# Encoder stage: the row-tile generator's PSUM rotation is widened from two bank pairs to three, sharing the third pair with the convolution, and its waits are reworked

A Trainium2 kernel in raw Bass, reviewed for correctness before it was run.

## The reference

~~~python
import numpy as np
import jax
import jax.numpy as jnp
def _softmax(x, axis=-1):
    return jax.nn.softmax(x, axis=axis)
def _gelu(x):
    return jax.nn.gelu(x, approximate=True)
def _silu(x):
    return jax.nn.silu(x)
def _sigmoid(x):
    return jax.nn.sigmoid(x)
def _layernorm(x, axis=-1, eps=1e-5):
    m = jnp.mean(x, axis=axis, keepdims=True)
    v = jnp.var(x, axis=axis, keepdims=True)
    return (x - m) / jnp.sqrt(v + eps)
def _scatter_add(tgt, idx, src, axis=0):
    return tgt.at[idx].add(src)
def _segment_sum(src, seg, n):
    return jax.ops.segment_sum(src, seg, n)
kernel_name = 'mk_conv_preact_d1_conv_nchw64_f793cb'
def setup_inputs(seed: int = 0):
    np.random.seed(seed)
    _w = jnp.asarray
    def _rec_inputs():
        import jax
        import jax.numpy as jnp
        _gk = jax.random.key(seed)
        x = -0.0002091 + 1 * jax.random.normal(jax.random.fold_in(_gk, 1), (8, 64, 224, 224), jnp.float32)
        return x
    x = _rec_inputs()
    def _L0_conv_setup():
        import jax, jax.numpy as jnp
        import numpy as np
        B, C, H, W = (8, 64, 224, 224)
        C3 = 3 * C
        DEC_LO = [-0.07576571478927333, -0.02963552764599851, 0.49761866763201545, 0.8037387518059161, 0.29785779560527736, -0.09921954357684722, -0.012603967262037833, 0.0322231006040427]
        DEC_HI = [-0.0322231006040427, -0.012603967262037833, 0.09921954357684722, 0.29785779560527736, -0.8037387518059161, 0.49761866763201545, 0.02963552764599851, -0.07576571478927333]
        _MX = [0, 0, 6, 0, 0, 1, 1, 4, 5, 1, 3, 0, 0, 0, 3, 2]
        _MY = [0, 1, 0, 5, 2, 0, 2, 0, 0, 6, 0, 4, 6, 3, 5, 2]
        _S = H // 7
        def _dct_filter(h, w, mapper_x, mapper_y, channel):
            cp = channel // len(mapper_x)
            def basis(u, n):
                b = np.cos(np.pi * u * (np.arange(n) + 0.5) / n) / np.sqrt(n)
                return b * np.sqrt(2.0) if u != 0 else b
            filt = np.zeros((channel, h, w), np.float32)
            for i, (u, v) in enumerate(zip(mapper_x, mapper_y)):
                filt[i * cp:(i + 1) * cp] = np.outer(basis(u, h), basis(v, w))
            return jnp.asarray(filt)
        DCT_LOW = _dct_filter(H, W, [u * _S for u in _MX], [v * _S for v in _MY], C)
        DCT_HIGH = _dct_filter(H, W, [u * _S for u in _MX], [v * _S for v in _MY], C3)
        def _circ(x, filt, dil, axis):
            return sum((fk * jnp.roll(x, -k * dil, axis=axis) for k, fk in enumerate(filt)))
        def _swt2_level3(a):
            for dil in (1, 2):
                a = _circ(_circ(a, DEC_LO, dil, 1), DEC_LO, dil, 2)
            d = 4
            aL = _circ(a, DEC_LO, d, 1)
            aH = _circ(a, DEC_HI, d, 1)
            cA = _circ(aL, DEC_LO, d, 2)
            cH = _circ(aL, DEC_HI, d, 2)
            cV = _circ(aH, DEC_LO, d, 2)
            cD = _circ(aH, DEC_HI, d, 2)
            return (cA, cH, cV, cD)
        def conv3x3(x, w, b):
            y = jax.lax.conv_general_dilated(x, w, (1, 1), ((1, 1), (1, 1)), dimension_numbers=('NCHW', 'OIHW', 'NCHW'))
            return y + b[None, :, None, None]
        def conv1x1(x, w, b):
            return jnp.einsum('oc,nchw->nohw', w, x) + b[None, :, None, None]
        def _attention(x, dctw, Wd, bd, Wa, ba, W1, W2):
            y = jnp.sum(conv1x1(x, Wd, bd) * dctw[None], axis=(2, 3))
            scale = jax.nn.sigmoid(jax.nn.relu(y @ W1.T) @ W2.T)
            return conv1x1(x, Wa, ba) * scale[:, :, None, None]
        key = jax.random.key(seed)
        ks = jax.random.split(key, 17)
        def nrm(k, shape, scale=1.0):
            return (jax.random.normal(k, shape) * scale).astype(jnp.float32)
        return {'x': nrm(ks[0], (B, C, H, W)), 'W_id': nrm(ks[1], (C, C, 3, 3), 1 / np.sqrt(C * 9)), 'b_id': nrm(ks[2], (C,), 0.01), 'W_dl': nrm(ks[3], (C, C), 1 / np.sqrt(C)), 'b_dl': nrm(ks[4], (C,), 0.01), 'W_al': nrm(ks[5], (C, C), 1 / np.sqrt(C)), 'b_al': nrm(ks[6], (C,), 0.01), 'W1_low': nrm(ks[7], (C // 16, C), 1 / np.sqrt(C)), 'W2_low': nrm(ks[8], (C, C // 16), 1 / np.sqrt(C // 16)), 'W_dh': nrm(ks[9], (C3, C3), 1 / np.sqrt(C3)), 'b_dh': nrm(ks[10], (C3,), 0.01), 'W_ah': nrm(ks[11], (C3, C3), 1 / np.sqrt(C3)), 'b_ah': nrm(ks[12], (C3,), 0.01), 'W1_high': nrm(ks[13], (C3 // 16, C3), 1 / np.sqrt(C3)), 'W2_high': nrm(ks[14], (C3, C3 // 16), 1 / np.sqrt(C3 // 16)), 'W_enc': nrm(ks[15], (C, 4 * C, 3, 3), 1 / np.sqrt(4 * C * 9)), 'b_enc': nrm(ks[16], (C,), 0.01)}
    _L0_conv_all = _L0_conv_setup()
    _L0_conv_in = {k: v for k, v in _L0_conv_all.items() if k in ('W_id', 'b_id', 'W_dl', 'b_dl', 'W_al', 'b_al', 'W1_low', 'W2_low', 'W_dh', 'b_dh', 'W_ah', 'b_ah', 'W1_high', 'W2_high', 'W_enc', 'b_enc', )}
    del _L0_conv_all
    return {
        "x": x,
        "L0_conv_W_id": _L0_conv_in["W_id"],
        "L0_conv_b_id": _L0_conv_in["b_id"],
        "L0_conv_W_dl": _L0_conv_in["W_dl"],
        "L0_conv_b_dl": _L0_conv_in["b_dl"],
        "L0_conv_W_al": _L0_conv_in["W_al"],
        "L0_conv_b_al": _L0_conv_in["b_al"],
        "L0_conv_W1_low": _L0_conv_in["W1_low"],
        "L0_conv_W2_low": _L0_conv_in["W2_low"],
        "L0_conv_W_dh": _L0_conv_in["W_dh"],
        "L0_conv_b_dh": _L0_conv_in["b_dh"],
        "L0_conv_W_ah": _L0_conv_in["W_ah"],
        "L0_conv_b_ah": _L0_conv_in["b_ah"],
        "L0_conv_W1_high": _L0_conv_in["W1_high"],
        "L0_conv_W2_high": _L0_conv_in["W2_high"],
        "L0_conv_W_enc": _L0_conv_in["W_enc"],
        "L0_conv_b_enc": _L0_conv_in["b_enc"],
    }
def reference(x, L0_conv_W_id, L0_conv_b_id, L0_conv_W_dl, L0_conv_b_dl, L0_conv_W_al, L0_conv_b_al, L0_conv_W1_low, L0_conv_W2_low, L0_conv_W_dh, L0_conv_b_dh, L0_conv_W_ah, L0_conv_b_ah, L0_conv_W1_high, L0_conv_W2_high, L0_conv_W_enc, L0_conv_b_enc):
    import jax
    import jax.numpy as jnp
    def _L0_conv_ref(x, W_id, b_id, W_dl, b_dl, W_al, b_al, W1_low, W2_low, W_dh, b_dh, W_ah, b_ah, W1_high, W2_high, W_enc, b_enc):
        import jax, jax.numpy as jnp
        import numpy as np
        B, C, H, W = (8, 64, 224, 224)
        C3 = 3 * C
        DEC_LO = [-0.07576571478927333, -0.02963552764599851, 0.49761866763201545, 0.8037387518059161, 0.29785779560527736, -0.09921954357684722, -0.012603967262037833, 0.0322231006040427]
        DEC_HI = [-0.0322231006040427, -0.012603967262037833, 0.09921954357684722, 0.29785779560527736, -0.8037387518059161, 0.49761866763201545, 0.02963552764599851, -0.07576571478927333]
        _MX = [0, 0, 6, 0, 0, 1, 1, 4, 5, 1, 3, 0, 0, 0, 3, 2]
        _MY = [0, 1, 0, 5, 2, 0, 2, 0, 0, 6, 0, 4, 6, 3, 5, 2]
        _S = H // 7
        def _dct_filter(h, w, mapper_x, mapper_y, channel):
            cp = channel // len(mapper_x)
            def basis(u, n):
                b = np.cos(np.pi * u * (np.arange(n) + 0.5) / n) / np.sqrt(n)
                return b * np.sqrt(2.0) if u != 0 else b
            filt = np.zeros((channel, h, w), np.float32)
            for i, (u, v) in enumerate(zip(mapper_x, mapper_y)):
                filt[i * cp:(i + 1) * cp] = np.outer(basis(u, h), basis(v, w))
            return jnp.asarray(filt)
        DCT_LOW = _dct_filter(H, W, [u * _S for u in _MX], [v * _S for v in _MY], C)
        DCT_HIGH = _dct_filter(H, W, [u * _S for u in _MX], [v * _S for v in _MY], C3)
        def _circ(x, filt, dil, axis):
            return sum((fk * jnp.roll(x, -k * dil, axis=axis) for k, fk in enumerate(filt)))
        def _swt2_level3(a):
            for dil in (1, 2):
                a = _circ(_circ(a, DEC_LO, dil, 1), DEC_LO, dil, 2)
            d = 4
            aL = _circ(a, DEC_LO, d, 1)
            aH = _circ(a, DEC_HI, d, 1)
            cA = _circ(aL, DEC_LO, d, 2)
            cH = _circ(aL, DEC_HI, d, 2)
            cV = _circ(aH, DEC_LO, d, 2)
            cD = _circ(aH, DEC_HI, d, 2)
            return (cA, cH, cV, cD)
        def conv3x3(x, w, b):
            y = jax.lax.conv_general_dilated(x, w, (1, 1), ((1, 1), (1, 1)), dimension_numbers=('NCHW', 'OIHW', 'NCHW'))
            return y + b[None, :, None, None]
        def conv1x1(x, w, b):
            return jnp.einsum('oc,nchw->nohw', w, x) + b[None, :, None, None]
        def _attention(x, dctw, Wd, bd, Wa, ba, W1, W2):
            y = jnp.sum(conv1x1(x, Wd, bd) * dctw[None], axis=(2, 3))
            scale = jax.nn.sigmoid(jax.nn.relu(y @ W1.T) @ W2.T)
            return conv1x1(x, Wa, ba) * scale[:, :, None, None]
        res = conv3x3(x, W_id, b_id)
        cA, cH, cV, cD = _swt2_level3(x[0])
        cA_t = cA[None]
        high = jnp.stack([cH, cV, cD], axis=1).reshape(1, C3, H, W)
        low_att = _attention(cA_t, DCT_LOW, W_dl, b_dl, W_al, b_al, W1_low, W2_low)
        high_att = _attention(high, DCT_HIGH, W_dh, b_dh, W_ah, b_ah, W1_high, W2_high)
        dmt = jnp.concatenate([low_att, high_att], axis=1)
        out = jax.nn.leaky_relu(conv3x3(dmt, W_enc, b_enc), 0.01)
        return out + res
    def _gn(v, G=32, eps=1e-5):
        B_, C_, H_, W_ = v.shape
        g = v.reshape(B_, G, C_ // G, H_, W_)
        m = jnp.mean(g, axis=(2, 3, 4), keepdims=True)
        s = jnp.var(g, axis=(2, 3, 4), keepdims=True)
        return ((g - m) / jnp.sqrt(s + eps)).reshape(v.shape)
    def _ln_c(v, eps=1e-6):
        m = jnp.mean(v, axis=1, keepdims=True)
        s = jnp.var(v, axis=1, keepdims=True)
        return (v - m) / jnp.sqrt(s + eps)
    def _ln_t(v, eps=1e-5):
        m = jnp.mean(v, axis=-1, keepdims=True)
        s = jnp.var(v, axis=-1, keepdims=True)
        return (v - m) / jnp.sqrt(s + eps)
    def _to_tokens(v):
        B_, C_, H_, W_ = v.shape
        return v.reshape(B_, C_, H_ * W_).transpose(0, 2, 1)
    def _from_tokens(t, like):
        B_, C_, H_, W_ = like.shape
        return t.transpose(0, 2, 1).reshape(B_, C_, H_, W_)
    x = x + _L0_conv_ref(_gn(x), L0_conv_W_id, L0_conv_b_id, L0_conv_W_dl, L0_conv_b_dl, L0_conv_W_al, L0_conv_b_al, L0_conv_W1_low, L0_conv_W2_low, L0_conv_W_dh, L0_conv_b_dh, L0_conv_W_ah, L0_conv_b_ah, L0_conv_W1_high, L0_conv_W2_high, L0_conv_W_enc, L0_conv_b_enc)
    return x
_drawn_inputs = setup_inputs
def setup_inputs(seed=0):
    import zlib
    import numpy as np
    out = dict(_drawn_inputs(seed))
    spreads = {}
    factors = {'L0_conv_b_id': 8.0,
     'L0_conv_b_dl': 5.556,
     'L0_conv_b_al': 29.269,
     'L0_conv_b_ah': 27.209,
     'L0_conv_b_enc': 8.0}
    for name, (base, spread) in spreads.items():
        noise = np.random.default_rng([zlib.crc32(name.encode()), seed]).standard_normal(out[name].shape)
        drawn = base * np.exp(spread * noise) if base else spread * noise
        out[name] = jnp.asarray(drawn.astype(out[name].dtype))
    for name, factor in factors.items():
        out[name] = (out[name] * factor).astype(out[name].dtype)
    return out
~~~

## The kernel before

This version passed the check below.

Parts that the change does not touch are left out, as marked.

~~~python
from contextlib import ExitStack
import numpy as np
import concourse.bass as bass
from concourse import mybir
ALU = mybir.AluOpType
ACT = mybir.ActivationFunctionType
AX = mybir.AxisListType
F32 = mybir.dt.float32
F16 = mybir.dt.float16
B, C, H, W = 8, 64, 224, 224
HW = H * W
G = 32
P = 128
HALF = H // 2
EPS = 1e-5
TAPS = 9
WP = W + 2
R = 8
NB = HALF // R
RH = R + 2
NT = 2 * W
XS = 6
NREC = HALF // 2
LB = B - 1
CR = 8
NCH = HALF // CR
PER = CR // 2
ER = 8
NE = H // ER
EH = ER + 2
CH = 4
NTILE = W // 4
NI = 6
NODES = [0.0, 0.75, -0.75, 1.5, -1.5]
STEP = 0.75
VW = NI * NTILE
MN = CH * NTILE
EN = ER * W // 2
KEPT = HALF - 7 * (1 + 2 + 4)
CG = 8
NGR = C // CG
HR = HALF
GS = 2 * CG * HALF
SX = CR * W
ROWS = HR * P
DEC_LO = [-0.07576571478927333, -0.02963552764599851, 0.49761866763201545, 0.8037387518059161,
          0.29785779560527736, -0.09921954357684722, -0.012603967262037833, 0.0322231006040427]
DEC_HI = [-0.0322231006040427, -0.012603967262037833, 0.09921954357684722, 0.29785779560527736,
          -0.8037387518059161, 0.49761866763201545, 0.02963552764599851, -0.07576571478927333]
MX = [0, 0, 6, 0, 0, 1, 1, 4, 5, 1, 3, 0, 0, 0, 3, 2]
MY = [0, 1, 0, 5, 2, 0, 2, 0, 0, 6, 0, 4, 6, 3, 5, 2]
NK = len(MX)
NF = 7
SUM_L = float(np.sum(DEC_LO) ** 3)
SUM_H = float(np.sum(DEC_LO) ** 2 * np.sum(DEC_HI))
NG = 2 * NF
NS1 = 2 * H + NG
SUBBAND = [1, 2, 3]
# ... lines 59 to 125 left out
def conv_preact(nc, t, out):
    x = t["x"]
    scratch = nc.dram_tensor("row_filtered", (2, HALF, H, P), F32, kind="Internal").ap()
    with ExitStack() as top:
        def sb(stack, name, shape, dt=F32):
            return stack.enter_context(nc.sbuf_tensor(name, shape, dt))
        def sem(stack, name):
            return stack.enter_context(nc.semaphore(name))
        ps = top.enter_context(nc.psum_tensor("ps", [P, 8, 512], F32))
# ... lines 135 to 147 left out
        with ExitStack() as mid:
# ... lines 149 to 197 left out
            encoder(nc, x, t, scratch, rows_out, step_in, ps, psum, sb, sem, weff, u32, b32, bn, inside, e_max, einv, b_id, early, e_map, mv_all,
                    fw, s_in, s_hl, halo_hl, d_even, ab, bw, records7, scale_row, bias_row)
        main(nc, x, out, psum, sb, sem, early, e_map, partner, mv_all, norm_all, w_hi, w_lo, w_max)
def normalise(engine, signal, count, v, scale_row, bias_row):
    if v.shape[2] == 1:
        vs, vb = [v.rearrange(p, s=2) for p in ("w h r (s c) -> w (h r s) c", "w h r (s c) -> w (h r) (s c)")]
    elif v.shape[2] == CH:
        vs, vb = v.rearrange("w h r (s c) -> w (h r s) c", s=2), v.rearrange("w h r e -> w (h r) e")
    else:
        vs, vb = v.rearrange("w h r (s c) -> w h (r s) c", s=2), v
    scale, bias = scale_row[0:HALF, :].unsqueeze(1), bias_row[0:HALF, :, :].rearrange("w s c -> w (s c)").unsqueeze(1)
# ... lines 209 to 213 left out
def before_maps(nc, x, t, scratch, psum, sb, sem, rows, rows_out, step_in, xg, pool_of, spot, u_sum, mv, names, c3, partner, fw, halo, s_in,
                s_hl, halo_hl, shared, spare, w_hi, w_lo, w_max, b_id, scale_row, bias_row, norm_all, u32, b32, even, inside, e_max, einv):
    with ExitStack() as s1:
# ... lines 217 to 301 left out
        CUT = (0, 6 * C, 9 * C)
        LAST = 3
        def part(k):
            return k // 2, k % 2
        def place(n):
            return (n % 8, 8) if n < LAST * C else (n % 4, 4)
        measured_in = [range(0, 5), range(5, 12), range(12, 16), ()]
        FIRST = 24
        after = {"mean": 3, "variance": 9, "project": 15, "weigh": 23, "squeeze": 29, "excite": 33, "bias": 39,
                 "weights0": 45, "weights1": 49, "weights2": 53, "weights3": 57}
        stage_at = {n: s for s, n in after.items()}
        small, low_bank = psum[7], psum[6]
        with nc.Block() as block:
            @block.sync
            def _(sp):
# ... lines 317 to 321 left out
                def write(k):
# ... lines 323 to 326 left out
                    if k == 2:
                        first = FIRST
                        sp.dma_start(scratch[wc, :, 0:FIRST, :].rearrange("w r e -> w (r e)"),
                                     rows[hh][:, 0:FIRST, :, :].rearrange("w r s c -> w (r s c)")).then_inc(rows_first, 16)
                    sp.dma_start(scratch[wc, :, HR * hh + first:HR * hh + HR, :].rearrange("w r e -> w (r e)"),
                                 rows[hh][:, first:HR, :, :].rearrange("w r s c -> w (r s c)")).then_inc(rows_out[hh], 16)
# ... lines 333 to 376 left out
            def _(pe):
# ... lines 378 to 422 left out
                def bias():
                    pe.wait_ge(was_ready, 6)
                    for n in range(2):
                        cols = slice(CUT[n], CUT[n + 1])
                        o = psum[6 + n][0:1, 0:CUT[n + 1] - CUT[n]]
                        pe.matmul(o, bs[0:C, 0:1], c3["enc_low"][:, cols], start=True, stop=False)
                        for g in range(2):
                            mm = pe.matmul(o, bs[:, 1 + g:2 + g], c3["enc_high"][:, g, cols], start=False, stop=(n == 1 and g == 1))
                        if n == 0:
                            pe.matmul(psum[6][0:1, 4 * C:5 * C], c3["b_enc"][:, :], c3["ident"][0:C, :], start=False, stop=True)
                    mm.then_inc(e_done, 1)
                def weights(k):
                    sw, n = k // 2, k % 2
                    cols = slice(CUT[n], CUT[n + 1])
                    if k == 2:
                        pe.wait_ge(sum_ready, 6)
                        pe.wait_ge(ends_ready, 4)
                    for sh in range(2):
                        o = psum[4 + k][C * sh:C * sh + C, 0:CUT[n + 1] - CUT[n]]
                        sub = 2 * sh + sw
                        if sub == 0:
                            pe.matmul(o, was_low, c3["enc_low"][:, cols], start=True, stop=True)
# ... lines 445 to 455 left out
                for k in range(4):
                    wc, hh = part(k)
                    first = 0 if hh == 0 else N0
                    width = N0 if hh == 0 else NS1 - N0
                    reach = HR + NG - KEPT if hh == 0 else HR - KEPT
                    for c in range(C):
                        n, g = C * k + c, c // CG
                        if hh == 0 and c % CG == 0:
                            pe.wait_ge(group_in[g], 32 * wc + 32)
                        bank, places = place(n)
                        if k == LAST and c < 4:
                            pe.wait_ge(act_rows, C // 2 * LAST)
                            pe.wait_ge(dve_rows, C // 2 * LAST)
                        elif n >= 8:
                            pe.wait_ge(act_rows if n % 2 == 0 else dve_rows, (n - places) // 2 + 1)
                        o = psum[bank][0:HALF, :]
                        near, far = hh, 1 - hh
                        pe.matmul(o[:, 0:width], xg[g][:, near, c % CG, :], fh[:, near, first:first + width], start=True, stop=False)
                        far_out = last_rows(psum[bank][0:HALF, :], 0, reach)
                        pe.matmul(far_out, xg[g][:, far, c % CG, :], last_rows(fh[:, far, :], first, reach),
                                  start=False, stop=True).then_inc(product, 1)
                        if k == LAST and c in stage_at:
                            stages[stage_at[c]]()
            @block.scalar
            def _(act):
# ... lines 481 to 492 left out
                def bias():
# ... lines 494 to 498 left out
                    for j, kx, v in ((0, 0, -1.0), (3, 2, -64 / 27)):
                        for n in range(2):
                            g = psum[6 + n][0:1, 0:CUT[n + 1] - CUT[n]].rearrange("p (y x e) -> p y x e", x=3, e=C)
                            act.activation(brow[:, 1, 2 * n:2 + n, j, :], g[:, :, kx, :], ACT.Copy, scale=v).then_inc(ends_ready, 1)
                def split_hi(u):
# ... lines 504 to 506 left out
                for k in range(4):
# ... lines 508 to 510 left out
                    for c in range(0, C, 2):
                        n = C * k + c
                        bank, _ = place(n)
                        act.wait_ge(product, n + 1)
                        ps = psum[bank][0:HALF, 0:256]
                        ins = act.copy(rows[hh][:, :, :, c].rearrange("w r s -> w s r"),
                                       ps[:, 0:2 * HR].rearrange("w (s r) -> w s r", s=2))
# ... lines 518 to 534 left out
            def _(dve):
# ... lines 536 to 596 left out
                def weigh():
                    dve.wait_ge(y_done, 1)
                    for g in range(3):
                        m = C if g == 0 else 96
                        step(dve.tensor_tensor_reduce(junk[0:m, g, :], low_bank[0:m, 200 + NK * g:200 + NK * g + NK],
                                                      c3["pick"][0:m, g, :], 1.0, 0.0, ALU.mult, ALU.add,
# ... lines 603 to 614 left out
                def bias():
                    dve.wait_ge(e_done, 1)
                    g = [psum[6 + n][0:1, 0:CUT[n + 1] - CUT[n]].rearrange("p (y x e) -> p y x e", x=3, e=C) for n in range(2)]
                    for n in range(2):
                        dve.tensor_copy(s_taps[:, 2 * n:2 + n, :], g[n][:, :, 0, :]).then_inc(sum_ready, 1)
# ... lines 620 to 625 left out
                def weights(k, part):
                    sw, n = k // 2, k % 2
                    v = psum[4 + k][:, 0:CUT[n + 1] - CUT[n]]
                    g = v.rearrange("p (y x e) -> p y x e", x=3, e=C)
                    ys, ny = slice(2 * n, 2 + n), 2 - n
                    s, q = even[:, 0, 0:ny, :], even[:, 1, 0:ny, :]
                    near, far = NODES[1], NODES[3]
                    def node(i, w, p):
                        step(dve.scalar_tensor_tensor(u32[:, sw, i, ys, :], g[:, :, 1, :], p, w, ALU.mult, ALU.add))
                    if part == 0:
                        dve.wait_ge(e_done, 2 + k)
                        dve.wait_ge(emx_set, 1)
                        dve.wait_ge(rows_out[0], 32)
                        dve.tensor_reduce(emx[:, k:k + 1], v, AX.X, ALU.max, apply_absolute_value=True).then_inc(emax_part, 1)
                        step(dve.tensor_copy(u32[:, sw, 0, ys, :], g[:, :, 0, :]))
                        step(dve.scalar_tensor_tensor(s, g[:, :, 2, :], near * near, u32[:, sw, 0, ys, :], ALU.mult, ALU.add))
                    if part == 1:
                        step(dve.scalar_tensor_tensor(q, g[:, :, 2, :], far * far, u32[:, sw, 0, ys, :], ALU.mult, ALU.add))
                        dve.tensor_copy(u32[:, sw, NI - 1, ys, :], g[:, :, 2, :])
                    if part == 2:
                        node(1, s, near)
# ... lines 647 to 656 left out
                for k in range(4):
# ... lines 658 to 672 left out
                    for c in range(1, C, 2):
                        n = C * k + c
                        bank, _ = place(n)
                        dve.wait_ge(product, n + 1)
                        ps = psum[bank][0:HALF, 0:256]
                        ins = dve.tensor_copy(rows[hh][:, :, :, c].rearrange("w r s -> w s r"),
                                              ps[:, 0:2 * HR].rearrange("w (s r) -> w s r", s=2))
                        if hh == 0:
                            ins = dve.tensor_copy(u_sum[:, wc, c, :], ps[:, 2 * HR:N0])
                        ins.then_inc(dve_rows, 1)
                        if k == 2 and c < C // 2:
                            for cc in (c - 1, c):
                                aggregate(cc)
                        done, now = len(todo) * (c // 2) // (C // 2), len(todo) * (c // 2 + 1) // (C // 2)
                        for g, cc in todo[done:now]:
                            measure(g, cc)
                        if k == LAST and stage_at.get(c) in stages:
                            stages[stage_at[c]]()
                        for j in range(4):
                            for part_no in range(4):
                                if k == LAST and c == after[f"weights{j}"] + 2 * part_no - (2 if part_no == 3 and j == 3 else 0):
                                    weights(j, part_no)
                    if k == 2:
# ... lines 696 to 729 left out
                    .then_inc(emax_all, 1)
def encoder(nc, x, t, scratch, rows_out, step_in, ps, psum, sb, sem, weff, u32, b32, bn, inside, e_max, einv, b_id, early, e_map, mv_all,
            fw, s_in, s_hl, halo_hl, d_even, ab, bw, records, scale_row, bias_row):
    with ExitStack() as s4:
        d = [d_even, sb(s4, "d_odd", [P, 2, EH, 2, VW], F16)]
        SH, CHR, CHN = SX // 2, CR // 2, 2 * NCH
        sx = [early[:, SH * i:SH * i + SH] for i in range(4)]
        pads_set = sem(s4, "pads_set")
        weights_high = sem(s4, "weights_high")
        weights_ready = sem(s4, "weights_ready")
        bchain = sem(s4, "bchain")
        normal = sem(s4, "normal4")
        s_ready = sem(s4, "s_ready4")
        s_high = sem(s4, "s_high")
        s_split = sem(s4, "s_split")
        gen_done = sem(s4, "gen_done")
        hi_done = sem(s4, "hi_done")
        lo_done = sem(s4, "lo_done")
        carried = sem(s4, "carried")
        conv_done = sem(s4, "conv_done")
        second_copied = sem(s4, "second_copied")
        ab_done = sem(s4, "ab_done")
        scaled = sem(s4, "scaled")
        pos_done = sem(s4, "pos_done")
        z_part = sem(s4, "z_part")
        z_done = sem(s4, "z_done")
        leaky_done = sem(s4, "leaky_done")
        map_done = sem(s4, "map_done")
        stat_in = [sem(s4, f"stat_in{i}") for i in range(4)]
        stat_used = sem(s4, "stat_used")
        aggregated = sem(s4, "aggregated7")
        FIRST = EH - 1
        NCK = CHN * LB
        CPS = 8
        NU = 2 * NE
        def fresh(step):
            return 0 if step == NE - 1 else ER - 1 if step == NE - 2 else ER
        def tile_of(step, k):
            return FIRST + ER * step + k
        def rows_of(u):
            return CH - 1 if u == NU - 1 else CH
        def part_of(n):
            v = e_map[:, n * EN:(n + 1) * EN] if n < NE else early[:, (n - NE) * EN:(n - NE + 1) * EN]
            return v.rearrange("p (k n) -> p k n", k=4)
        def z_of(step):
            return part_of(step + 2)
        def side_of(step):
            return part_of(step + 3)
        LATE = (ROWS - 2 * SX) // EN
        with nc.Block() as block:
            @block.sync
            def _(sp):
                def load(u):
                    if u == HALF // CH - 1:
                        sp.wait_ge(rows_out[1], 32)
                    sp.wait_ge(s_split, u - 3)
                    for wc in range(2):
                        sp.dma_start(s_in[u % 2][:, wc, 0:rows_of(u), :].rearrange("w r e -> w (r e)"),
                                     scratch[wc, :, CH * u + 1:CH * u + 1 + rows_of(u), :].rearrange("w r e -> w (r e)"))\
                          .then_inc(step_in[u % 2], 16)
                def load_stats(k):
                    if k >= NCK:
                        return
                    if k >= 4:
                        sp.wait_ge(stat_used, k - 3)
                    j, c = k // CHN, k % CHN
                    for s in range(2):
                        sp.dma_start(sx[k % 4][C * s:C * s + C, :],
                                     x[j + 1, :, s * HALF + c * CHR:s * HALF + c * CHR + CHR, :].rearrange("c h w -> c (h w)"))\
                          .then_inc(stat_in[k % 4], 16)
                sp.wait_ge(rows_out[0], 32)
                for k in range(2):
                    load_stats(k)
                for u in (4, 5):
                    load(u)
                for k in range(2, 4):
                    load_stats(k)
                for step in range(NE):
                    for i in range(CPS):
                        if i in (1, CPS - 1) and 2 * step + 6 + i // 2 // 3 < NU:
                            load(2 * step + 6 + i // 2 // 3)
                        if step:
                            load_stats(CPS * (step - 1) + 4 + i)
            @block.tensor
            def _(pe):
                def gen(tile, lhs):
                    if tile >= 2:
                        pe.wait_ge(lo_done, tile - 1)
                    for sw in range(2):
                        def tiles(v):
                            return v.rearrange("p (i t) -> p i t", i=NI)
                        def both(v):
                            return tiles(v)[:, :, 2:NTILE].rearrange("p i (h t) -> p i h t", h=2)[:, :, :, 13:27]
                        o = psum[2 * (tile % 2) + sw][:, 0:VW]
                        for k, (a, b) in enumerate(((0, 0), (0, 1), (1, 0))):
                            v = fw[:, 1, b, sw * VW:sw * VW + VW]
                            pe.matmul(tiles(o)[:, :, 15:NTILE], lhs[:, 1, a, :], tiles(v)[:, :, 15:NTILE], start=(k == 0), stop=False)
                        for k, (a, b) in enumerate(((0, 0), (0, 1), (1, 0))):
                            v = fw[:, 0, b, sw * VW:sw * VW + VW]
                            pe.matmul(tiles(o)[:, :, 0:15], lhs[:, 0, a, :], tiles(v)[:, :, 0:15], start=False, stop=False)
                            mm = pe.matmul(both(o), lhs[:, 0, a, :], both(v), start=False, stop=(k == 2))
                    mm.then_inc(gen_done, 1)
                def add_bias(o, i, row):
                    j, v = (0, 1, 2, None, None, 3)[i], 1 if i == NI - 1 else 0
                    parts = [(0, 1, 0), (1, 4, 1)] if row == 0 else [(0, 3, 1), (3, 4, 2)] if row == H - 4 else [(0, 4, 1)]
                    for a, b, kind in parts:
                        m = inside[:, kind:kind + 1, v, :].broadcast_to((P, b - a, NTILE))
                        mm = pe.matmul(o[:, a * NTILE:b * NTILE], bw[:, j, :], m, start=False, stop=(b == 4))
                    return mm
                def conv(step, bank, pair):
                    n = step % 2
                    for place, i in enumerate(pair):
                        o = [psum[bank][C * s:C * s + C, MN * place:MN * place + MN] for s in range(2)]
                        pieces = [(a, b, sw, ky) for a, b in ((0, 0), (0, 1), (1, 0)) for sw in range(2) for ky in range(3)]
                        biased = i not in (3, 4)
                        for k, (a, b, sw, ky) in enumerate(pieces):
                            for s in range(2):
                                r = 4 * s + ky
                                mm = pe.matmul(o[s], weff[a][:, sw, i, ky, :], d[n][:, b, r:r + 4, sw, NTILE * i:NTILE * i + NTILE],
                                               start=(k == 0), stop=(k == len(pieces) - 1 and not biased))
                        if biased:
                            for s in range(2):
                                mm = add_bias(o[s], i, ER * step + 4 * s)
                    return mm
                gen(0, halo_hl)
                for k in range(ER):
                    gen(1 + k, s_hl[k // CH][:, :, k % CH, :, :])
                pe.wait_ge(pads_set, 3)
                pe.wait_ge(weights_ready, 2)
                for step in range(NE):
                    for k in range(fresh(step)):
                        u = 2 * step + 2 + k // CH
                        if k % CH == 0:
                            pe.wait_ge(s_split, u - 1)
                        gen(tile_of(step, k), s_hl[u % 2][:, :, k % CH, :, :])
                    pe.wait_ge(lo_done, FIRST + ER * step - (step == NE - 1))
                    if step == NE - 1:
                        pe.wait_ge(pads_set, 4)
                    if step:
                        pe.wait_ge(carried, step)
                        pe.wait_ge(ab_done, step)
                    conv(step, 5, (1, 2))
                    conv(step, 6, (3, 4)).then_inc(conv_done, 1)
                    if step:
                        pe.wait_ge(z_done, step)
                    conv(step, 4, (0, 5)).then_inc(conv_done, 1)
            @block.scalar
            def _(act):
                def hi(tile, slot, r):
                    act.wait_ge(gen_done, tile + 1)
                    q = 2 * (tile % 2)
                    act.copy(d[slot][:, 0, r, :, :], ps[:, q:q + 2, 0:VW]).then_inc(hi_done, 1)
                def split_hi(u):
                    act.wait_ge(s_ready, u - 1)
                    act.wait_ge(gen_done, CH * (u - 1) + 1)
                    act.copy(s_hl[u % 2][:, :, :, 0, :].rearrange("w h r e -> w (h r) e"),
                             s_in[u % 2].rearrange("w h r e -> w (h r) e")).then_inc(s_high, 1)
                def put(step):
                    act.wait_ge(leaky_done, step + 1)
                    o = e_map[:, step * EN:(step + 1) * EN].rearrange("p (n k) -> p k n", k=4)
                    for k in range(4):
                        ins = act.activation(o[:, k, :], z_of(step)[:, k, :], ACT.Identity, scale=e_max[:, k:k + 1], bias=b_id[:, 0:1])
                    ins.then_inc(map_done, 1)
                def scale(step):
                    act.wait_ge(ab_done, step + 1)
                    if step == LATE - 4:
                        act.wait_ge(rows_out[1], 32)
                    if step == NE - 3:
                        act.wait_ge(stat_used, NCK)
                    if step:
                        act.wait_ge(leaky_done, step)
                    side = side_of(step)
                    for k in (3, 1, 2):
                        ins = act.activation(side[:, k, :], ab[:, k % 2, 1, :], ACT.Copy, scale=2.0 ** k)
                    ins.then_inc(scaled, 1)
                def positive(step):
                    act.wait_ge(z_done, step + 1)
                    act.activation(side_of(step), z_of(step), ACT.Relu, scale=99.0).then_inc(pos_done, 1)
                def copy_second(step):
                    act.wait_ge(conv_done, 2 * step + 1)
                    if step:
                        act.wait_ge(z_part, step)
                    act.copy(ab[:, 1, :, :], ps[:, 5:7, MN:2 * MN]).then_inc(second_copied, 1)
                for k in range(FIRST):
                    hi(k, 0, 1 + k)
                    if k == 1:
                        act.activation(weff[0].rearrange("p s i y e -> p (s i y e)"), u32.rearrange("p s i y e -> p (s i y e)"),
                                       ACT.Identity, scale=einv[:, 0:1]).then_inc(weights_high, 1)
                    if k == 5:
                        split_hi(2)
                split_hi(3)
                for step in range(NE):
                    m = (step + 1) % 2
                    if step:
                        act.wait_ge(conv_done, 2 * step)
                    for k in range(fresh(step)):
                        hi(tile_of(step, k), m, 2 + k)
                        if step and k == 2:
                            scale(step - 1)
                        if k == 4 and 2 * step + 4 < NU:
                            split_hi(2 * step + 4)
                        if step and k == 6:
                            positive(step - 1)
                    if step == NE - 1:
                        scale(step - 1)
                        positive(step - 1)
                    if step + 1 < NE:
                        act.wait_ge(lo_done, FIRST + ER * step)
                        act.copy(d[m][:, :, 0:2, :, :].rearrange("p a r s w -> p a (r s w)"),
                                 d[step % 2][:, :, ER:EH, :, :].rearrange("p a r s w -> p a (r s w)")).then_inc(carried, 1)
                    if 2 * step + 5 < NU:
                        split_hi(2 * step + 5)
                    copy_second(step)
                    if step:
                        put(step - 1)
                scale(NE - 1)
                positive(NE - 1)
                put(NE - 1)
            @block.vector
            def _(dve):
                def lo(tile, slot, r):
                    dve.wait_ge(hi_done, tile + 1)
                    q = 2 * (tile % 2)
                    dve.tensor_tensor(d[slot][:, 1, r, :, :], ps[:, q:q + 2, 0:VW], d[slot][:, 0, r, :, :], ALU.subtract)\
                       .then_inc(lo_done, 1)
                def stat(j):
                    k, i = j // 2, j % 2
                    if k >= NCK:
                        return
                    if i == 0 and k % CHN == 0 and k:
                        dve.wait_ge(aggregated, k // CHN)
                    if i == 0:
                        dve.wait_ge(stat_in[k % 4], 32 * (k // 4) + 32)
                    ins = dve.bn_stats(records[:, 2 * (k % CHN) + i, :], sx[k % 4][:, i * NT:i * NT + NT])
                    if i == 1:
                        ins.then_inc(stat_used, 1)
                        if k % CHN == CHN - 1:
                            dve.wait_ge(stat_used, k + 1)
                            dve.bn_aggr(mv_all[:, k // CHN, :], records[:, :, :].rearrange("p a b -> p (a b)")).then_inc(aggregated, 1)
                def pairs(step):
                    dve.wait_ge(second_copied, step + 1)
                    dve.tensor_tensor(ab[:, 0, :, :], ps[:, 5:7, 0:MN], ab[:, 1, :, :], ALU.add)
                    ins = dve.tensor_tensor(ab[:, 1, :, :], ps[:, 5:7, 0:MN], ab[:, 1, :, :], ALU.subtract)
                    ins.then_inc(ab_done, 1)
                def outer(step):
                    dve.wait_ge(z_part, step + 1)
                    dve.wait_ge(conv_done, 2 * step + 2)
                    z = z_of(step)
                    dve.tensor_tensor(z[:, 0, :], psum[4][:, 0:MN], z[:, 0, :], ALU.add)
                    dve.tensor_tensor(z[:, 3, :], psum[4][:, MN:2 * MN], z[:, 3, :], ALU.add).then_inc(z_done, 1)
                for a in range(2):
                    dve.memset(d[0][:, a, 0, :, :], 0.0).then_inc(pads_set, 1)
                dve.memset(bw[:, :, :], 0.0).then_inc(pads_set, 1)
                for k in range(FIRST):
                    lo(k, 0, 1 + k)
                    if k == 1:
                        dve.wait_ge(weights_high, 1)
                        dve.scalar_tensor_tensor(weff[1].rearrange("p s i y e -> p (s i y e)"), u32.rearrange("p s i y e -> p (s i y e)"),
                                                 einv[:, 0:1], weff[0].rearrange("p s i y e -> p (s i y e)"), ALU.mult, ALU.subtract)\
                           .then_inc(weights_ready, 1)
                dve.tensor_scalar(bn[0:6, :], b32[0:6, :], einv[0:6, 0:1], None, ALU.mult).then_inc(bchain, 1)
                dve.wait_ge(pads_set, 3)
# ... lines 992 to 996 left out
                for step in range(NE):
                    m = (step + 1) % 2
                    if step and step + 1 < NE:
                        dve.wait_ge(conv_done, 2 * step)
                    if step == NE - 2:
                        dve.memset(d[m][:, :, EH - 1, :, :], 0.0).then_inc(pads_set, 1)
                    now = 16 * (step - 1)
                    for k in range(fresh(step)):
                        lo(tile_of(step, k), m, 2 + k)
                        if step:
                            stat(now)
                            now += 1
                        if step and k == 5:
                            outer(step - 1)
                    if step == NE - 1:
                        outer(step - 1)
                    while step and now < 16 * step - 3:
                        stat(now)
                        now += 1
                    pairs(step)
                    while step and now < 16 * step:
                        stat(now)
                        now += 1
                outer(NE - 1)
            @block.gpsimd
            def _(pool):
# ... lines 1023 to 1030 left out
                def inner(step):
                    pool.wait_ge(ab_done, step + 1)
                    if step:
                        pool.wait_ge(leaky_done, step)
# ... lines 1035 to 1066 left out
def main(nc, x, out, psum, sb, sem, early, e_map, partner, mv_all, norm_all, w_hi, w_lo, w_max):
    with ExitStack() as s5:
# ... lines 1069 to 1100 left out
        TOP, BOTTOM = 0, NB - 1
# ... lines 1102 to 1104 left out
        def uses(i, b):
            return i if b in (TOP, BOTTOM) else 3 * i + (b - 1) // 4
        def last_band(i, b):
            if b in (TOP, BOTTOM):
                return NB * i + b - NB
            return NB * i + b - 4 if b > 4 else NB * i + b - 6
        with nc.Block() as block:
            @block.sync
            def _(sp):
                def load(i, b):
                    slot = slot_of(b)
                    sp.wait_ge(evac, 8 * (NB + last_band(i, b) + 1))
                    for s in (1, 0):
                        lo_row, hi_row = 0, RH
                        if b == TOP and s == 0:
                            lo_row = 1
                        if b == BOTTOM and s == 1:
                            hi_row = RH - 1
                        row0 = HALF * s + R * b - 1
# ... lines 1124 to 1135 left out
                AHEAD = 4
# ... lines 1137 to 1139 left out
                with sp.Fori(0, B - 1) as i:
                    for b in range(NB):
                        store(i, b)
                        load(i, b + AHEAD) if b + AHEAD < NB else load(i + 1, b + AHEAD - NB)
                for b in range(NB):
                    store(B - 1, b)
# ... lines 1146 to 1169 left out
            def _(dve):
                def split(i, b):
# ... lines 1172 to 1176 left out
                    if b in (TOP, BOTTOM):
                        lanes, row = (up, 0) if b == TOP else (dn, RH - 1)
                        ins.then_inc(edge_set, 1)
                        dve.wait_ge(edge_set, 2 + 2 * i + (1 if b == TOP else 2))
                        dve.memset(x_hi[p][lanes, row, :], 0.0)
                        ins = dve.memset(x_lo[p][lanes, row, :], 0.0)
                    ins.then_inc(lo_ready, 1)
                def read_out(i, b):
                    n, p, slot = NB * i + b, b % 2, slot_of(b)
                    dve.wait_ge(stored[p], 64 * (n // 2 if isinstance(n, int) else 7 * i + b // 2) + 64)
                    for g in range(2):
                        dve.wait_ge(tiles, 2 * n + g + 5)
                        for r in range(2):
                            for k in range(2):
                                o, lanes = slice(C * k, C * k + C), slice(C * r, C * r + C)
                                c = (1 + 4 * k + 2 * g) * W
                                dve.scalar_tensor_tensor(stage[p][o, r, g, :], psum[4 * p + 2 * g + r][o, 0:NT], w_max[lanes, 0:1],
                                                         xs[slot][lanes, c:c + NT], ALU.mult, ALU.add).then_inc(evac, 1)
                count = [0]
# ... lines 1196 to 1211 left out
                step(dve.tensor_copy(quad[:, 1:4, :, :].rearrange("p a j b -> p a (j b)"),
                                     psum[7][:, 0:6 * LB].rearrange("p (a n) -> p a n", a=3)))
                step(dve.tensor_copy(quad[:, 0, :, :], mv_all[:, :, :]))
                step(dve.tensor_reduce(gsum[:, 0, :], quad[:, :, :, 0].rearrange("p a j -> p j a"), AX.X, ALU.add))
# ... lines 1216 to 1232 left out
                with dve.Fori(0, B - 1) as i:
                    for b in range(NB):
                        split(i, b + 1) if b + 1 < NB else split(i + 1, 0)
                        read_out(i, b)
                for b in range(NB):
# ... lines 1238 to 1241 left out
            def _(pe):
                def conv(n, p):
# ... lines 1244 to 1247 left out
                    for g in range(2):
                        for j, (w, v, t) in enumerate(pieces):
                            ky, kx = t // 3, t % 3
                            for r in range(2):
                                lanes = slice(C * r, C * r + C)
                                for k in range(2):
                                    y = 4 * k + 2 * g + ky
                                    mm = pe.matmul(psum[4 * p + 2 * g + r][C * k:C * k + C, 0:NT], w[lanes, t, :],
                                                   v[lanes, y:y + 2, kx:kx + W], start=(j == 0), stop=(j == len(pieces) - 1))
                        mm.then_inc(tiles, 1)
                for k in range(3):
                    mm = pe.matmul(psum[7][:, 2 * LB * k:2 * LB * k + 2 * LB], partner[:, k, :],
                                   mv_all[:, :, :].rearrange("p j b -> p (j b)"), start=True, stop=True)
                mm.then_inc(partners_done, 1)
# ... lines 1262 to 1280 left out
def kernel(**inputs):
# ... lines 1282 to 1311 left out
    tensors = {k[3:]: nc.dram_tensor(k, v.shape, mybir.dt.from_np(v.dtype), kind="ExternalInput").ap()
               for k, v in arrays.items()}
    out = nc.dram_tensor("out", (B, C, H, W), F32, kind="ExternalOutput").ap()
# ... lines 1315 to 1318 left out
~~~

## The change

The encoder generates row tiles on the tensor engine, which the scalar and vector engines then split into high and low fp16 parts. The change gives these tiles three PSUM bank pairs (0-1, 2-3 and 5-6) instead of two, so the tensor engine can run one tile further ahead of the split. Banks 5 and 6 also hold two of the convolution's accumulators, so tiles take that pair only between the previous step's `pairs` read-out and the current step's convolution. The rotation restarts at each step, and the waits on `lo_done` and `ab_done` are rewritten to match.

~~~diff
--- before.py
+++ after.py
@@ -765,8 +765,11 @@
         def fresh(step):
             return 0 if step == NE - 1 else ER - 1 if step == NE - 2 else ER
         def tile_of(step, k):
             return FIRST + ER * step + k
+        def banks_of(tile):
+            k = tile if tile < FIRST else (tile - FIRST) % ER
+            return (0, 2, 5)[k % 3]
         def rows_of(u):
             return CH - 1 if u == NU - 1 else CH
         def part_of(n):
             v = e_map[:, n * EN:(n + 1) * EN] if n < NE else early[:, (n - NE) * EN:(n - NE + 1) * EN]
@@ -812,16 +815,21 @@
                             load_stats(CPS * (step - 1) + 4 + i)
             @block.tensor
             def _(pe):
                 def gen(tile, lhs):
-                    if tile >= 2:
+                    k = tile if tile < FIRST else (tile - FIRST) % ER
+                    if k >= 3:
+                        pe.wait_ge(lo_done, tile - 2)
+                    elif k == 2 and tile >= FIRST + ER:
+                        pe.wait_ge(ab_done, (tile - FIRST) // ER)
+                    elif tile >= FIRST:
                         pe.wait_ge(lo_done, tile - 1)
                     for sw in range(2):
                         def tiles(v):
                             return v.rearrange("p (i t) -> p i t", i=NI)
                         def both(v):
                             return tiles(v)[:, :, 2:NTILE].rearrange("p i (h t) -> p i h t", h=2)[:, :, :, 13:27]
-                        o = psum[2 * (tile % 2) + sw][:, 0:VW]
+                        o = psum[banks_of(tile) + sw][:, 0:VW]
                         for k, (a, b) in enumerate(((0, 0), (0, 1), (1, 0))):
                             v = fw[:, 1, b, sw * VW:sw * VW + VW]
                             pe.matmul(tiles(o)[:, :, 15:NTILE], lhs[:, 1, a, :], tiles(v)[:, :, 15:NTILE], start=(k == 0), stop=False)
                         for k, (a, b) in enumerate(((0, 0), (0, 1), (1, 0))):
@@ -867,8 +875,9 @@
                         pe.wait_ge(pads_set, 4)
                     if step:
                         pe.wait_ge(carried, step)
                         pe.wait_ge(ab_done, step)
+                    pe.wait_ge(lo_done, tile_of(step, min(6, fresh(step))))
                     conv(step, 5, (1, 2))
                     conv(step, 6, (3, 4)).then_inc(conv_done, 1)
                     if step:
                         pe.wait_ge(z_done, step)
@@ -876,9 +885,9 @@
             @block.scalar
             def _(act):
                 def hi(tile, slot, r):
                     act.wait_ge(gen_done, tile + 1)
-                    q = 2 * (tile % 2)
+                    q = banks_of(tile)
                     act.copy(d[slot][:, 0, r, :, :], ps[:, q:q + 2, 0:VW]).then_inc(hi_done, 1)
                 def split_hi(u):
                     act.wait_ge(s_ready, u - 1)
                     act.wait_ge(gen_done, CH * (u - 1) + 1)
@@ -948,9 +957,9 @@
             @block.vector
             def _(dve):
                 def lo(tile, slot, r):
                     dve.wait_ge(hi_done, tile + 1)
-                    q = 2 * (tile % 2)
+                    q = banks_of(tile)
                     dve.tensor_tensor(d[slot][:, 1, r, :, :], ps[:, q:q + 2, 0:VW], d[slot][:, 0, r, :, :], ALU.subtract)\
                        .then_inc(lo_done, 1)
                 def stat(j):
                     k, i = j // 2, j % 2
~~~

## The check

The check is the build for the chip, then a run in the instruction-level simulator with its race detector on. The run must end, and the outputs must be finite and agree with the reference within bounds. The ways it can end:

A. it passes
B. a data race: two accesses to the same memory (SBUF, PSUM or DRAM) that nothing orders, a PSUM bank conflict among them
C. a semaphore race: a wait that different increments can meet, or an increment or clear that is not ordered with a wait and can change what the wait sees
D. deadlock or hang: instructions wait on each other for ever, whether the build finds the cycle, the simulator stops, or the run times out
E. NaN or inf turns up in an output or on the way
F. wrong values: finite, but they differ from the reference by more than the check allows
G. a read of memory that was never written or still holds another tile's data, or an access out of bounds
H. the build refuses the kernel: no space, an operand or instruction that the hardware rules do not allow, or a check of the builder such as low-precision accumulation
I. the chip stops the program with an error

## The review, before the run

**Constants.** `NE` = 28, `ER` = 8 and `FIRST` = 9. `fresh` is 8 for steps 0-25, 7 for step 26 and 0 for step 27. `banks_of` gives 0,2,5,0,2,5,0,2,5 for the nine prologue tiles and 0,2,5,0,2,5,0,2 within a step.

**Reuse of gen banks.** `lo` of tile t brings `lo_done` to t+1, and it waits on `hi_done`, so `lo_done` also covers the scalar read.
- k >= 3: the previous owner is tile-3. `pe.wait_ge(lo_done, tile - 2)` is exactly enough.
- k = 0 of a later step: bank 0 was last used by k = 6, which is tile-2. The wait of tile-1 is exact.
- k = 1: bank 2 was last used by k = 7, again tile-2. Safe.
- Step 0: tiles 9, 10 and 11 follow tiles 6, 7 and 8 in their banks. The waits of 8, 9 and 10 cover them.
- Tiles 0-2 have no wait. Tile 2 is new in banks 5-6, which the previous block used. Tiles 0 and 1 already relied on the block boundary in the same way. Safe.

**Banks 5-6, convolution to gen.** At step s >= 1, k = 2 waits for `ab_done` >= s. That is signalled by the last subtract of `pairs(s-1)`, which itself waits on `second_copied`. Both readers of the convolution's sums are therefore finished. Safe.

**Banks 5-6, gen to convolution.** The last tile there in a step is k = 5. Its `lo` brings the count to `tile_of(step, 6)`, which is what the new wait asks for when `fresh` is 8 or 7. Steps 0-26 are ordered.

**Earlier deadlock.** In steps 0-25 the old gen of k = 7 already waited for `lo` of k = 5, so the new wait adds no cycle. At step 26 it waits for one more `lo`, which DVE reaches without needing that step's convolution. Of PE's own work, the `ab_done` wait at k = 2 needs nothing later than the previous step's convolution, which PE has already issued.

**Last step.** This place deserves the least trust. The new line is `pe.wait_ge(lo_done, tile_of(step, min(6, fresh(step))))`. At step 27 `fresh` is 0, so it asks for `tile_of(27, 0)` = 9 + 8*27 = 225.

The increments of `lo_done` are 9 in the prologue, 26*8 = 208 in steps 0-25, 7 in step 26 and none in step 27. The total is 224. `tile_of(27, 0)` is not the number of tiles generated so far, because step 26 makes only seven.

The older wait just above handles this: `FIRST + ER * step - (step == NE - 1)` gives 224. The new wait lacks that correction, and no `lo` remains to raise the count.

PE therefore stops before `conv(27, 5, (1, 2))`, with `conv_done` at 54. `copy_second(27)` on ACT waits for 55. `pairs(27)` on DVE waits for `second_copied` = 28. The pool engine's `inner(27)` waits for `ab_done` = 28. None of these can proceed, and nothing outside PE can release it.

**Semaphore ownership.** Every `lo_done` and `ab_done` increment shown comes from DVE in program order, so no wait can be met by a foreign increment. A hidden `lo_done` increment in the omitted lines would have made the earlier exact counts wrong.

**PSUM accumulation.** Each gen tile still opens each bank with `start=(k == 0)`. This clears the written bits of that 2 KiB bank, as the Trainium skill's PSUM page describes, so stale convolution sums are overwritten. The convolution opens its own groups the same way.

**Shapes, dtypes, numerics.** `ps[:, q:q + 2, 0:VW]` with q = 5 covers banks 5 and 6, and 336 fp32 columns fit a bank. `hi`, `lo` and `gen` all use `banks_of`, so they agree on addresses. No arithmetic changes.

Chances: A 2%, B 2%, C 1%, D 93%, E 0.5%, F 0.5%, G 0.5%, H 0.3%, I 0.2%.

Forecast: D

## The result

The version deadlocked.

~~~text
DeadlockException: Deadlock detected!
simulate(): machine quiescent with 42 timeline(s) still parked — deadlock:
  core 0 I-13396: parked on DeviceAcquire { device: Engine { engine: PE, component: WAIT_STAGE }, role: OTHER, parts: DeviceParts { mask: 65535, mode: 0 } }
  core 0 I-13396: parked on SemWait { wait: SyncWait { sync_type: semaphore, id: 169, ant_name: Some("lo_done"), wait_mode: sem_ge_imm, wait_value: Some(225), wait_reg: None }, receive_overhead_ns: 29 }
  core 0 I-13397: parked on DeviceAcquire { device: Engine { engine: PE, component: WAIT_STAGE }, role: OTHER, parts: DeviceParts { mask: 65535, mode: 0 } }
  core 0 I-13398: parked on DeviceAcquire { device: Engine { engine: PE, component: WAIT_STAGE }, role: OTHER, parts: DeviceParts { mask: 65535, mode: 0 } }
  core 0 I-13399: parked on DeviceAcquire { device: Engine { engine: PE, component: WAIT_STAGE }, role: OTHER, parts: DeviceParts { mask: 65535, mode: 0 } }
  core 0 I-13400: parked on DeviceAcquire { device: Engine { engine: PE, component: WAIT_STAGE }, role: OTHER, parts: DeviceParts { mask: 65535, mode: 0 } }
  core 0 I-13401: parked on DeviceAcquire { device: Engine { engine: PE, component: WAIT_STAGE }, role: OTHER, parts: DeviceParts { mask: 65535, mode: 0 } }
  core 0 I-13402: parked on DeviceAcquire { device: Engine { engine: PE, component: WAIT_STAGE }, role: OTHER, parts: DeviceParts { mask: 65535, mode: 0 } }
  core 0 I-13403: parked on DeviceAcquire { device: Engine { engine: PE, component: WAIT_STAGE }, role: OTHER, parts: DeviceParts { mask: 65535, mode: 0 } }
  core 0 I-1341
~~~

## The repair

A later version passed the same check. Against the failing version:

~~~diff
--- before.py
+++ after.py
@@ -870,19 +870,20 @@
                         if k % CH == 0:
                             pe.wait_ge(s_split, u - 1)
                         gen(tile_of(step, k), s_hl[u % 2][:, :, k % CH, :, :])
                     pe.wait_ge(lo_done, FIRST + ER * step - (step == NE - 1))
                     if step == NE - 1:
                         pe.wait_ge(pads_set, 4)
                     if step:
                         pe.wait_ge(carried, step)
                         pe.wait_ge(ab_done, step)
-                    pe.wait_ge(lo_done, tile_of(step, min(6, fresh(step))))
+                    if fresh(step):
+                        pe.wait_ge(lo_done, tile_of(step, 6))
                     conv(step, 5, (1, 2))
                     conv(step, 6, (3, 4)).then_inc(conv_done, 1)
                     if step:
                         pe.wait_ge(z_done, step)
                     conv(step, 4, (0, 5)).then_inc(conv_done, 1)
             @block.scalar
             def _(act):
                 def hi(tile, slot, r):
                     act.wait_ge(gen_done, tile + 1)
~~~

## Why

**The fault.** It is one added line on the tensor engine, just before the convolutions of each step:

`pe.wait_ge(lo_done, tile_of(step, min(6, fresh(step))))`

The line is meant to hold the convolution until the step's last tile in banks 5-6, the one with k = 5, has been read. `lo` of tile t brings `lo_done` to t + 1, so the count after k = 5 is `tile_of(step, 6)`. `min(6, fresh(step))` is 6 wherever `fresh` is 8 or 7, that is in steps 0 to 26, and there the line is right.

In step 27 `fresh` is 0. The line then asks for `tile_of(27, 0)` = 9 + 8 * 27 = 225. `tile_of` counts eight tiles for every earlier step, but step 26 makes only seven.

**The count that exists.** The vector engine calls `lo` 9 times in the prologue, 26 * 8 = 208 times in steps 0-25, 7 times in step 26 and never in step 27. The total is 224. The older wait a few lines above reaches that number, because it subtracts `(step == NE - 1)`: 9 + 216 - 1 = 224.

**Code order.**
- PE, step 27: the waits for `lo_done` 224, `pads_set` 4, `carried` 27 and `ab_done` 27, then the wait for 225, then `conv(27, 5, (1, 2))`.
- DVE: its last `lo` is in step 26. Its step 27 holds `outer(26)`, `stat` calls that return at once because k is past `NCK` = 196, and `pairs(27)`. None of these adds to `lo_done`.

PE therefore waits for an increment that no instruction still carries. It is not a ring in which each engine holds what the next one needs.

The other engines stop as a consequence. `conv_done` stays at 2 * 27 = 54, `copy_second(27)` on ACT needs 55, and `pairs(27)` on DVE needs `second_copied` at 28.

**The message.** I-13396 on PE is parked on `lo_done` with `wait_value: Some(225)`. No other shown line asks for 225. The highest tile is 223, so `gen` never asks for more than 222. The older wait asks for 224 at most, and the new wait asks for 223 in step 26. The PE instructions listed after it are parked on the same `WAIT_STAGE`.

**The repair.** The guard is the change that matters. Under it `min` would always give 6, so writing 6 changes no value, and nothing else differs.

`if fresh(step):` drops the wait in step 27, and `tile_of(step, 6)` is the same number as before in steps 0-26. It is a cure. Step 27 writes no tile into banks 5-6. The last one written there, k = 5 of step 26, needs a count of 223, which step 26's own wait and the 224 wait both cover. The readers of step 26's convolution are covered by `pe.wait_ge(ab_done, step)`.

`banks_of` and the three waits in `gen` are unchanged in the version that passed, so they do not by themselves cause the hang.

**Not settled.** The tool text is cut off, so where ACT, DVE and the pool engine were parked is read from the code. The final value of `lo_done` is not printed; 224 is a count from the source. No run shows whether the third bank pair makes the kernel faster.

## On a chip

The fault would hang a chip too: the wait for 225 is part of the program and only 224 increments exist, so the PE queue would stop there until the execute timed out. This rests on the count in the code and on the Trainium skill's page "Debugging Trainium Hangs", which names unsatisfiable semaphore waits among the usual causes; a run on a chip was not run.

## The review in hindsight

The review was right, in the letter and in the line. The step that decided it was putting the shortened last trips into the new wait: `fresh` is 0 in step 27, so the line asks for 225, against 9 + 208 + 7 = 224 increments.

The comparison with the neighbouring wait, which carries `- (step == NE - 1)`, confirmed it. That term exists because step 26 makes seven tiles, and the new line lacked it. The wait value it predicted, 225, is the one that the tool printed.

Its clearance of the bank reuse, k by k, also held: the repaired version passed with those lines unchanged.

## What to carry to other kernels

When a wait value is computed from a regular formula such as base + size * trip, evaluate it on the trips that are cut short or empty, and compare it with the total of increments that really exist. A `min` that clamps an offset inside a trip does not correct the base, which still counts full earlier trips. If an older wait on the same semaphore carries a correction term for the last trip, check whether a new one beside it needs a correction there too; before skipping the wait on that trip, check that other waits already order what it guards.
